# A change to a kernel

A Trainium2 kernel in raw Bass. Each change is traced through the code before it is run; then its result is given, and at the end why.

## The inputs

From the reference program:

~~~python
kernel_name = 'mk_gnn_resnorm_d2_gnn_r8_a703b8'
~~~

The reference program's inputs, by name, type and shape:

~~~text
x: float32 [6250, 160]
src: int32 [200000]
dst: int32 [200000]
edge_attr_16: float32 [200000, 16]
edge_attr_32: float32 [200000, 32]
edge_attr_4: float32 [200000, 4]
node_vec1: float32 [6250, 1]
L0_gnn_W1: float32 [64, 8, 64]
L0_gnn_W2: float32 [32, 8, 64]
L0_gnn_W3: float32 [64, 8, 32]
L0_gnn_W4: float32 [32, 8, 32]
L0_gnn_Wm: float32 [160, 160]
L0_gnn_bm: float32 [160]
L0_gnn_Wu: float32 [320, 160]
L0_gnn_bu: float32 [160]
L1_gnn_Wfc1: float32 [16, 64]
L1_gnn_Wfc2: float32 [64, 192]
L1_gnn_Wsc0: float32 [64, 64]
L1_gnn_Wsc1: float32 [32, 32]
L1_gnn_Wl1_0: float32 [64, 64]
L1_gnn_Wl1_1: float32 [32, 32]
L1_gnn_Wl2_s: float32 [96, 64]
L1_gnn_Wl2_v: float32 [96, 32]
L1_gnn_Wa: float32 [96, 1]
~~~

## The kernel

This version passes the check below. Parts that the changes do not touch are left out, as marked.

~~~python
import concourse.bass as bass
from concourse import mybir
from contextlib import ExitStack
import numpy as np
fp32 = mybir.dt.float32
bf16 = mybir.dt.bfloat16
i32 = mybir.dt.int32
ALU = mybir.AluOpType
ACT = mybir.ActivationFunctionType
AX = mybir.AxisListType
P = 128
N_NODES = 6250
# ... lines 13 to 15 left out
TILES = 1568
# ... lines 17 to 25 left out
VW = 8
EP = 16
EPOCHS = TILES // EP
MASK_PARTS = 4
MASK_TILES = EP // MASK_PARTS
BLOCKS = -(-TILES // P)
SRC_BUCKETS = -(-N_NODES // P)
# ... lines 33 to 40 left out
SPANC = TILES // SPANS
SPAN_PAIRS = SPANC // (2 * EP)
UNITS = SRC_BUCKETS // SPAN_PAIRS
FIRST_UNITS = (UNITS + 1) // 2
QUAD = 4
QUADS = TILES // QUAD
QUAD_EDGES = QUAD * P
# ... lines 48 to 54 left out
        self.name, self.shift, self.by_tile = name, shift, by_tile
# ... lines 56 to 70 left out
def alloc_rank(ctx, nc, g, banks, counts_only, stage="", beside=None):
    R = Rank()
    def sb(n, s, d=fp32):
        return ctx.enter_context(nc.sbuf_tensor(f"{stage}{g.name}_{n}", s, d))
    def sem(n):
        return nc.alloc_semaphore(name=f"{stage}{g.name}_{n}")
# ... lines 77 to 95 left out
        R.earlier = sb("earlier", [P, GROUPS, P], bf16)
        R.count = sb("count", [P, Q, 4, LO])
        R.fresh = sb("fresh", [P, Q, 4, LO])
        R.picked = sb("picked", [P, GROUPS, LO])
        R.pos_f = sb("pos_f", [P, TILES])
# ... lines 101 to 137 left out
        last = nc.vector.tensor_tensor(
            tile[:, par, :, :], R.digits[:, d, bass.ds(step * GROUPS, GROUPS)].unsqueeze(2).broadcast_to([P, GROUPS, size]),
            C["iota"][:, 0:size].unsqueeze(1).broadcast_to([P, GROUPS, size]), ALU.is_equal)
# ... lines 141 to 146 left out
        last = nc.tensor.matmul(R.ps_h[:, q, :, :], hi, lo, start=start and q == 0, stop=stop and q == Q - 1)
    return last
def rank_vector(nc, dve, g, R, C, node, s_node, rounds, counting=True, placing=True):
    done = [0]
    def link(ins):
        done[0] += 1
        ins.then_inc(R.s_dve, 1)
        dve.wait_ge(R.s_dve, done[0])
# ... lines 155 to 193 left out
            last = nc.vector.tensor_tensor(R.count[:, q, :, :], C["own_group"], small[:, 13, :].unsqueeze(1).broadcast_to([P, 4, LO]), ALU.mult)
# ... lines 195 to 199 left out
        first = done[0]
# ... lines 201 to 223 left out
        link(nc.vector.tensor_tensor_reduce(out=R.junk[:, 0:n], in0=R.mask[:, 0:n], in1=values, scale=1.0, scalar=0.0,
                                            op0=ALU.mult, op1=ALU.add, accum_out=out))
# ... lines 226 to 230 left out
            sum_below(R.s_row[:, :], R.ones[:, 0:g.buckets], C["tile_end"][:, c:c + 1], R.tile_last[:, c:c + 1])
# ... lines 232 to 273 left out
        link(nc.vector.tensor_tensor_reduce(out=R.junk[:, :], in0=R.mask[:, :], in1=ones, scale=1.0, scalar=0.0,
                                            op0=ALU.mult, op1=ALU.add, accum_out=R.vtab[:, 0, c:c + 1]))
        link(nc.vector.tensor_tensor_reduce(out=R.junk[:, :], in0=R.mask[:, :], in1=R.ds_row[:, :], scale=1.0, scalar=0.0,
                                            op0=ALU.mult, op1=ALU.add, accum_out=R.vtab[:, 1, c:c + 1]))
# ... lines 278 to 281 left out
def rank_tensor(nc, pe, g, R, C, counting=True, placing=True):
# ... lines 283 to 304 left out
            last = nc.tensor.transpose(R.ps_t[:, q, :], R.onehot_hi[:, par, 4 * q:4 * q + 4, :].rearrange("p g d -> p (g d)"), C["ident16"])
# ... lines 306 to 311 left out
            nc.tensor.matmul(R.ps_eq[:, b, 0:Q, :], C["ident16"], C["not_earlier"], start=True, stop=False)
# ... lines 313 to 338 left out
def rank_scalar(nc, act, g, R, C, D, placing=True):
# ... lines 340 to 384 left out
        "iota": np.tile(np.arange(P, dtype=np.float32), (P, 1)),
        "ident": np.eye(P, dtype=np.float32),
        "not_earlier": np.tile(-(k[:, None] >= k[None, :]).astype(np.float32), (1, Q)),
# ... lines 388 to 403 left out
            out["tile_end"] = (np.arange(P * g.tile_cols, dtype=np.float32) * P + (P - 1)).reshape(P, g.tile_cols)
# ... lines 405 to 407 left out
class Scatter:
    def __init__(self, ctx, nc, s_begun, name, width):
        self.name, self.width = name, width
        self.stage = ctx.enter_context(nc.sbuf_tensor(f"{name}_stage", [P, 2, CHUNK, width], fp32))
        self.place = ctx.enter_context(nc.sbuf_tensor(f"{name}_place", [P, 2, CHUNK], i32))
        self.s_in = [nc.alloc_semaphore(name=f"{name}_in{r}") for r in range(2)]
        self.s_out = [nc.alloc_semaphore(name=f"{name}_out{r}") for r in range(2)]
        self.s_begun = s_begun
        self.s_staged = nc.alloc_semaphore(name=f"{name}_staged")
def load_attributes(engine, S, parts, t, r, size=CHUNK):
# ... lines 418 to 450 left out
def load_rank_constants(nc, ctx, sem, A, ident, ident16, iota, first, stage=""):
    G0, G1 = A["groupings"]
    def sb(n, s, d=fp32):
        return ctx.enter_context(nc.sbuf_tensor(stage + n, s, d))
    iota16 = sb("iota16", [P, LO], bf16)
    if not first:
        not_earlier32 = sb("not_earlier32", [P, Q * P])
        not_earlier = sb("not_earlier", [P, Q * P], bf16)
        tile_end = sb("tile_end", [P, G0.tile_cols])
    if not first:
        own_group = sb("own_group", [P, 4, LO])
    sums = {n: sb(n, [P, P]) for n in (() if first else ("all_groups", "groups_before", "digits_before"))}
    visit_no = {g.name: sb("visit_" + g.name, [P, g.cols]) for g in (() if first else (G0, G1))}
    s_const, s_made = sem(stage + "s_const"), sem(stage + "s_made")
    consts = [] if first else [(own_group, A["own_group"].rearrange("p (g l) -> p g l", l=LO))]
    consts += [(sums[n], A[n]) for n in sums] + [(visit_no[n], A["visit_" + n]) for n in visit_no]
    consts += [(ident, A["ident"]), (iota, A["iota"])] if first else [(not_earlier32, A["not_earlier"]), (tile_end, A["tile_end"])]
    def load(sp):
        for tile, dram in consts:
            sp.dma_start(tile[:], dram).then_inc(s_const, 16)
    def make(dve):
        dve.wait_ge(s_const, 16 * len(consts))
        if first:
            nc.vector.tensor_copy(ident16[:, :], ident[:, :]).then_inc(s_made, 1)
# ... lines 475 to 490 stand in the diff
    VG = 4
# ... lines 492 to 501 left out
    with outer:
        def sb_in(ctx, stage=""):
            return lambda n, s, d=fp32: ctx.enter_context(nc.sbuf_tensor(stage + n, s, d))
        def ps_in(ctx, stage=""):
            return lambda n, s, d=fp32: ctx.enter_context(nc.psum_tensor(stage + n, s, d))
        def sem_in(ctx, stage=""):
            return lambda n: ctx.enter_context(nc.semaphore(stage + n))
        sb = sb_in(outer)
# ... lines 510 to 513 left out
        ident = sb("ident", [P, P])
        ident16 = sb("ident16", [P, P], bf16)
        iota = sb("iota", [P, P])
        out_of_order = sb("out_of_order", [1, 1], i32)
# ... lines 518 to 530 left out
        def edges_out_of_order(engine):
            return engine.value_load(out_of_order[0:1, 0:1], min_val=0, max_val=4 * SLOTS)
        with nc.cleanup_on_exit(), ExitStack() as ctx:
# ... lines 534 to 540 stand in the diff
            bucket = sb("bucket", [P, TILES], bf16)
            next_place = sb("next_place", [P, SRC_BUCKETS])
            base_i = sb("base_i", [1, EPOCHS], i32)
            neg_at = sb("neg_at", [P, TILES + 2 * EP], bf16)
# ... lines 545 to 567 left out
            def load_rows(sp, n, r):
                flat = rel_rows[bass.ds(n * EP, EP), :].rearrange("(o t) e -> o (t e)", o=1)
                sp.dma_start(rel_row[:, r, :], flat.broadcast_to([P, EP * P])).then_inc(s_rows[r], 16)
            def fill(engine, k):
                row = engine.value_load(fill_i[0:1, k:k + 1], min_val=0, max_val=(GROUPS_MAX - 1) * GROUP_ROWS)
                engine.dma_start(msgs[bass.ds(row, GROUP_ROWS), :].rearrange("(p h j) w -> p h (j w)", p=P, h=2),
                                 zeros[:, :].unsqueeze(1).broadcast_to([P, 2, 2 * MSG])).then_inc(s_filled, 16)
            with ExitStack() as pro:
# ... lines 576 to 595 stand in the diff
                before = sb("before", [P, P])
# ... lines 597 to 607 stand in the diff
                group_no = sb("group_no", [P, GROUPS_MAX])
                past = sb("past", [P, GROUPS_MAX])
                end_col = sb("end_col", [SRC_BUCKETS, 1])
                group_f = sb("group_f", [1, 2, GROUPS_MAX])
# ... lines 612 to 638 stand in the diff
                        for tile, dram in ((w_xy[0:64, 0:512], W1), (w_xy[0:64, 512:768], W3), (w_xy[64:96, 0:512], W2), (w_xy[64:96, 512:768], W4),
# ... lines 640 to 656 left out
                    def _(pool):
                        nc.gpsimd.memset(src_t[:, FULL, :], 0).then_inc(s_blank, 1)
                        nc.gpsimd.memset(dst_t[:, FULL, :], 0).then_inc(s_blank, 1)
                        nc.gpsimd.memset(zeros[:, :], 0.0).then_inc(s_made, 16)
                        nc.gpsimd.memset(stage[:, :, :, :], 1.0)
                    @block.vector
                    def _(dve):
                        nc.vector.memset(w_z[NV:2 * NV, :], 0.0)
                        nc.vector.memset(xz[NV:2 * NV, :], 0.0)
                        nc.vector.memset(ones16[:, :], 1.0).then_inc(s_made, 16)
                        nc.vector.memset(one[:, :], 1.0).then_inc(s_made, 16)
# ... lines 668 to 706 stand in the diff
                        nc.vector.tensor_copy(first_q[:, :], first_f[:, :, :].rearrange("o n (a v) -> o (n a) v", v=QUAD)[:, :, 0])
                        nc.vector.tensor_scalar(base_f[:, :], first_f[:, :, 0], float(NODE_ROWS - P), None, ALU.min).then_inc(s_base, 1)
# ... lines 709 to 723 stand in the diff
                            ins.then_inc(s_small, 1)
                            dve.wait_ge(s_small, done[0])
                        dve.wait_ge(s_counted, SRC_BUCKETS)
# ... lines 727 to 736 left out
                        link(nc.vector.tensor_scalar(next_place[:, :], small[:, 6, :], -1.0, None, ALU.add))
                        link(nc.vector.tensor_scalar(small[0:1, 7, :], small[0:1, 5, :], float(GROUP_ROWS), -float(GROUP_ROWS), ALU.mult, ALU.add))
                        nc.vector.tensor_copy(fill_i[:, :], small[0:1, 7, :]).then_inc(s_ends, 1)
# ... lines 740 to 768 stand in the diff
                        nc.vector.tensor_scalar(past[0:SRC_BUCKETS, :], group_no[0:SRC_BUCKETS, :], end_col[:, 0:1], None, ALU.is_ge).then_inc(s_past, 1)
                        nc.vector.tensor_scalar(group_f[0:1, 1, :], group_no[0:1, :], small[0:1, 5, SRC_BUCKETS - 1:SRC_BUCKETS], None, ALU.is_ge).then_inc(s_group, 1)
                        nc.vector.tensor_scalar(small[0:1, 7, 1:2], small[0:1, 5, SRC_BUCKETS - 1:SRC_BUCKETS], -1.0, None, ALU.add).then_inc(s_group, 1)
                        dve.wait_ge(s_group_ps, 1)
                        dve.wait_ge(s_group, 2)
                        nc.vector.tensor_tensor(group_f[0:1, 0, :], ps_n[0:1, 0:GROUPS_MAX], group_f[0:1, 1, :], ALU.add).then_inc(s_group, 1)
# ... lines 775 to 779 left out
                        nc.vector.tensor_scalar(small[0:1, 7, 2:3], small[0:1, 5, SRC_BUCKETS - 1:SRC_BUCKETS], float(GROUP_UNROLL - 1), None, ALU.add).then_inc(s_group, 1)
                        dve.wait_ge(s_group, 7)
                        nc.vector.tensor_copy(small_i[0:1, 0, 0:1], small[0:1, 7, 2:3]).then_inc(s_group, 1)
                        dve.wait_ge(s_group, 8)
# ... lines 784 to 796 stand in the diff
                        act.wait_ge(s_ends, 1)
                        act.wait_ge(s_made, 16 * 9)
                        for k in range(1, SRC_BUCKETS, 2):
                            fill(act, k)
                    @block.tensor
                    def _(pe):
                        def rows_of(tile, b):
                            rows = P if b < FULL else REST
                            return tile[0:rows, b, :], rows
                        pe.wait_ge(s_bucket_t, 1)
                        for b in range(BLOCKS):
                            cols, rows = rows_of(bucket_t, b)
# ... lines 809 to 811 left out
                        for k in range(SRC_BUCKETS):
                            pe.wait_ge(s_in, k + 1)
                            for b in range(BLOCKS):
                                rows = P if b < FULL else REST
# ... lines 816 to 818 left out
                        pe.wait_ge(s_local_t, 1)
                        pe.wait_ge(s_bucket, 1)
                        for b in range(BLOCKS):
# ... lines 822 to 829 stand in the diff
                        pe.wait_ge(s_neg, 1)
                        for c in range(SPANS):
                            if c:
                                pe.wait_ge(s_neg_at, c)
                            nc.tensor.matmul(ps_w[:, 0:SPANC], all_ones[0:1, :], neg_f[:, :, :].rearrange("o n k -> o (n k)")[:, c * SPANC:(c + 1) * SPANC],
                                             start=True, stop=True).then_inc(s_neg_ps, 1)
# ... lines 836 to 839 left out
            with ExitStack() as main:
# ... lines 841 to 847 left out
                eq = sb("eq2", [P, UNITS, SPANC], bf16)
                off = sb("off2", [P, FIRST_UNITS, SPANC], bf16)
                found = sb("found", [P, SPANC])
                place = sb("place", [P, 2, EP], i32)
                ps_y = [ps(f"ps_y{b}", [P, 512]) for b in range(3)]
                ps_m = [ps(f"ps_m{b}", [P, 512]) for b in range(4)]
                ps_at = ps("ps_at", [P, 512])
                s_blank_y = sem("blank_y")
                s_ones, s_eq, s_run, s_took, s_next = (sem(n) for n in ("ones2", "eq2", "run2", "took2", "next2"))
                s_fresh, s_kept, s_off = sem("fresh2"), sem("kept2"), sem("off2")
# ... lines 858 to 874 left out
                limit = spare[1][:, 2048:2048 + 2 * NODES_OUT].rearrange("o (a q) -> o a q", q=NODES_OUT)
# ... lines 876 to 881 stand in the diff
                    return flat.rearrange("p (b e) -> p b e", e=QUAD_EDGES)
# ... lines 883 to 886 left out
                with nc.Block(no_gpsimd_drain=True) as block:
                    @block.sync
# ... lines 889 to 894 stand in the diff
                                load_rows(sp, t * 2 + r, r)
# ... lines 896 to 907 left out
                    def _(pool):
                        for r in range(2):
                            nc.gpsimd.memset(by_node[:, r, :, :], 0.0).then_inc(s_blank_y, 1)
                        def scatter(t, r, first=False, last=False):
                            n = t * 2 + r
                            if not first:
                                pool.wait_ge(s_out[r], t * (16 * EP))
                                pool.sem_inc(s_begun, 1)
# ... lines 916 to 922 stand in the diff
                                pool.wait_ge(s_mev, n * PAIRS0 + (BANKS + g + 1))
# ... lines 924 to 938 left out
                    def _(dve):
# ... lines 940 to 942 left out
                        bits = eq[:, :, :].bitcast(mybir.dt.uint16)
# ... lines 944 to 946 left out
                        def places(t, at, key, fresh, s, lo, hi):
                            def count(i):
                                if i == 0 and at is not None:
                                    dve.wait_ge(s_took, t * UNITS)
                                    dve.wait_ge(s_next, t * UNITS)
                                    dve.wait_ge(s_kept, t)
                                elif i > 1 or (i and at is not None):
                                    dve.wait_ge(s_took, t * UNITS + (i - 1))
                                    dve.wait_ge(s_next, t * UNITS + (i - 1))
                                if i in (0, FIRST_UNITS):
                                    dve.wait_ge(s_eq, t * 2 + (1 if i == 0 else 2))
                                nc.vector.tensor_tensor_scan(ps_run[:, i % 2, :], ps_one.broadcast_to([P, SPANC]), eq[:, i, :],
                                                             next_place[:, bass.ds(key + i, 1)], ALU.mult, ALU.add).then_inc(s_run, 1)
                            def take(i):
                                if i:
                                    dve.wait_ge(s_took, t * UNITS + i)
                                dve.wait_ge(s_run, t * UNITS + (i + 1))
                                dve.sem_inc(s_begun, 1)
                                nc.vector.copy_predicated(found[:, :], bits[:, i, :], ps_run[:, i % 2, :]).then_inc(s_took, 1)
                                nc.vector.tensor_copy(next_place[:, bass.ds(key + i, 1)], ps_run[:, i % 2, SPANC - 1:SPANC]).then_inc(s_next, 1)
# ... lines 967 to 1015 left out
                        def quad_tables():
                            links = [0]
                            def link(ins):
                                links[0] += 1
                                ins.then_inc(s_quad, 1)
                                dve.wait_ge(s_quad, links[0])
                            src_i, dst_i = quads(nat), quads(flipped)
                            src_f, dst_f = (by_node[:, r, :, :].rearrange("p c w -> p (c w)")[:, 0:4 * QUAD_EDGES].rearrange("p (b e) -> p b e", e=QUAD_EDGES) for r in range(2))
                            parts = ((slice(0, P), slice(0, QB)), (slice(0, QR), slice(QB, QB + 1)))
                            dve.wait_ge(s_attr, EPOCHS * 3)
                            dve.wait_ge(s_src_q, 32)
# ... lines 1027 to 1032 stand in the diff
                            link(nc.vector.memset(one_row[:, :], 1.0))
# ... lines 1034 to 1045 left out
                            link(nc.vector.tensor_tensor(wide[:, 2, 0:QUADS - 1], first_q[:, 1:], first_q[:, 0:QUADS - 1], ALU.subtract))
                            link(nc.vector.tensor_scalar(wide[:, 2, QUADS - 1:QUADS], first_q[:, LAST_QUAD:LAST_QUAD + 1], -1.0, float(N_NODES - 1), ALU.mult, ALU.add))
# ... lines 1048 to 1054 stand in the diff
                            nc.vector.tensor_scalar(split_q[:, 0, :], ps_at[:, 0:QUADS], row_no[:, 0:1], None, ALU.is_le)
                            nc.vector.tensor_scalar(split_q[:, 1, :], ps_at[:, 0:QUADS], row_no[:, 0:1], None, ALU.is_gt)
# ... lines 1057 to 1080 left out
                    def _(act):
# ... lines 1082 to 1103 left out
                        def find(t, r, at, key):
# ... lines 1105 to 1174 left out
                    def _(pe):
# ... lines 1176 to 1185 left out
                        XS, XX, XY, XZ = slice(0, 64), slice(64, 96), slice(96, 128), slice(0, 32)
# ... lines 1187 to 1237 left out
                        for r in range(2):
                            epoch(EPOCHS // 2 - 1, r, ahead=False)
# ... lines 1240 to 1245 stand in the diff
                                if c:
# ... lines 1247 to 1257 left out
        REST = 64 + NV + 1
# ... lines 1259 to 1269 left out
        def ranks(ctx, sem):
            sb, ps = sb_in(ctx, "any_"), ps_in(ctx, "any_")
            C, load, make = load_rank_constants(nc, ctx, sem, A, ident, ident16, iota, False, "any_")
            src, dst = (acc_a[:, n * TILES:(n + 1) * TILES].bitcast(i32) for n in range(2))
            s_src, s_dst = sem("s_src"), sem("s_dst")
# ... lines 1275 to 1309 left out
        def buckets(ctx, sem):
# ... lines 1311 to 1328 left out
            rel = sb("rel", [P, 2, VG])
# ... lines 1330 to 1363 left out
            def sync(sp):
# ... lines 1365 to 1374 left out
                XS, XX, XY = slice(0, 64), slice(64, 96), slice(96, 128)
# ... lines 1376 to 1415 left out
                def link(ins):
                    done[0] += 1
                    ins.then_inc(s_dve, 1)
                    dve.wait_ge(s_dve, done[0])
# ... lines 1420 to 1589 left out
                def sem(n):
                    return nc.alloc_semaphore(name=n)
# ... lines 1592 to 1612 left out
                def load(engine, t, u):
                    n = t * GROUP_UNROLL + u
                    row = engine.value_load(group_row[0:1, bass.ds(n, 1)], min_val=0, max_val=(GROUPS_MAX - 1) * GROUP_ROWS)
                    engine.wait_ge(s_sum, n + 1)
                    engine.dma_start(rows_in[:, u % RINGZ, :, :], msgs[bass.ds(row, GROUP_ROWS), :].rearrange("(p j) w -> p j w", p=P)).then_inc(s_in[u % RINGZ], 16)
# ... lines 1618 to 1651 left out
                def _(pool):
                    nc.gpsimd.memset(acc[:, :, :], 0.0).then_inc(s_clear, 1)
                    nc.gpsimd.memset(w_rest[:, :], 0.0).then_inc(s_wzero, 1)
                    nc.gpsimd.memset(wn_a[:, :, :], 0.0).then_inc(s_wzero, 1)
                    nc.gpsimd.memset(wn_b[:, :, :], 0.0).then_inc(s_wzero, 1)
# ... lines 1657 to 1731 left out
            def _(sp):
                with sp.If(edges_out_of_order(sp) > 0):
                    meet(sp, s_meet, 1)
                    ranked.load(sp)
                    meet(sp, s_meet, 2)
                    ranked.sync(sp)
                    meet(sp, s_meet, 3)
                    summed.sync(sp)
            @block.gpsimd
            def _(pool):
                with pool.If(edges_out_of_order(pool) > 0):
                    meet(pool, s_meet, 1)
                    meet(pool, s_meet, 2)
                    ranked.gpsimd(pool)
                    meet(pool, s_meet, 3)
                    summed.gpsimd(pool)
            @block.vector
            def _(dve):
                with dve.If(edges_out_of_order(dve) > 0):
                    meet(dve, s_meet, 1)
                    ranked.make(dve)
                    meet(dve, s_meet, 2)
                    ranked.vector(dve)
                    meet(dve, s_meet, 3)
                    summed.vector(dve)
            @block.scalar
            def _(act):
                with act.If(edges_out_of_order(act) > 0):
                    meet(act, s_meet, 1)
                    meet(act, s_meet, 2)
                    ranked.scalar(act)
                    meet(act, s_meet, 3)
                    summed.scalar(act)
            @block.tensor
            def _(pe):
                with pe.If(edges_out_of_order(pe) > 0):
                    meet(pe, s_meet, 1)
                    meet(pe, s_meet, 2)
                    ranked.tensor(pe)
                    meet(pe, s_meet, 3)
                    summed.tensor(pe)
# ... lines 1773 to 1790 left out
            s_one, s_sum, s_u = (sem(n) for n in ("one", "sum", "u"))
# ... lines 1792 to 1799 left out
                def _(sp):
                    for c, part in enumerate(PARTS):
                        sp.dma_start(xt_a[:, part], A["xT"][0:P, part]).then_inc(s_xt[c], 16)
                        sp.dma_start(rest[0:NV, part], A["xT"][P:D0, part]).then_inc(s_xt[c], 16)
                    for i in range(NODE_TILES):
                        sp.wait_ge(s_fs, i + 1)
                        sp.dma_start(f_tab[cols(i), :], out_fs[:, i % FB, 0, :]).then_inc(s_st[i % FB], 16)
                        sp.wait_ge(s_base1, i + 1)
                        sp.dma_start(base_tab[cols(i), :], out_fs[:, i % FB, 1, :]).then_inc(s_st[i % FB], 16)
                    for b in range(FB):
                        sp.wait_ge(s_st[b], 32 * len(range(b, NODE_TILES, FB)))
# ... lines 1811 to 1934 left out
            rel = sb("rel", [P, 2, BATCH1])
# ... lines 1936 to 1941 left out
            run = sb("run", [P, 2, BATCH1, W1_])
# ... lines 1943 to 1956 left out
            s_run = sem("run")
# ... lines 1958 to 2237 left out
            base = sb("base", [P, 2, D0])
            count = sb("count", [P, 2, 4])
# ... lines 2240 to 2251 left out
            s_last = sem("last")
# ... lines 2253 to 2259 left out
                def load(t, h, first):
                    i = t * AHEAD + h
                    if not first:
                        engine.wait_ge(s_t, i - AHEAD + 1)
                    engine.wait_ge(s_last, 2)
                    for b in (2 * half, 2 * half + 1):
                        row = engine.value_load(last_i[0:1, bass.ds(i * 4 + b, 1)], min_val=0, max_val=G1.visits - 1)
                        engine.dma_start(cur[:, h, b, :], sums_tab[bass.ds(row, 1), :, :].rearrange("o p w -> p (o w)")).then_inc(s_cur[half][h], 16)
# ... lines 2268 to 2450 left out
                base = sb("base", [P, D0])
                made = sb("made", [P, OUT])
# ... lines 2453 to 2481 left out
                s_base, s_out, s_last_base = sem("base"), sem("out"), sem("last_base")
# ... lines 2483 to 2709 left out
                    def take(i, added, full=full):
                        slot = act.value_load(tile_slot[0:1, bass.ds(i, 1)], min_val=0, max_val=SLOTS_E - 4)
                        act.wait_ge(s_add, added)
                        act.sem_inc(s_begun, 1)
                        nc.scalar.copy(full[:, :, :], sums[:, bass.ds(slot, 4), :]).then_inc(s_full, 1)
# ... lines 2715 to 2865 left out
            def _(sp):
                with sp.If(edges_out_of_order(sp) > 0):
                    meet(sp, s_meet, 1)
                    edges.sync(sp)
                    meet(sp, s_meet, 2)
                    nodes.sync(sp)
            @block.gpsimd
            def _(pool):
                with pool.If(edges_out_of_order(pool) > 0):
                    meet(pool, s_meet, 1)
                    edges.gpsimd(pool)
                    meet(pool, s_meet, 2)
                    nodes.gpsimd(pool)
            @block.vector
            def _(dve):
                with dve.If(edges_out_of_order(dve) > 0):
                    meet(dve, s_meet, 1)
                    edges.vector(dve)
                    meet(dve, s_meet, 2)
                    nodes.vector(dve)
            @block.scalar
            def _(act):
                with act.If(edges_out_of_order(act) > 0):
                    meet(act, s_meet, 1)
                    edges.scalar(act)
                    meet(act, s_meet, 2)
                    nodes.scalar(act)
            @block.tensor
            def _(pe):
                with pe.If(edges_out_of_order(pe) > 0):
                    meet(pe, s_meet, 1)
                    edges.tensor(pe)
                    meet(pe, s_meet, 2)
                    nodes.tensor(pe)
# ... lines 2900 to 2910 left out
    def pad(v, rows, value=0):
# ... lines 2912 to 2951 left out
    f32, int32 = my.dt.float32, my.dt.int32
    A, given = {"groupings": (G0, G1)}, {}
# ... lines 2954 to 2956 left out
        A[n] = nc.dram_tensor("in_" + n, v.shape, my.dt.from_np(v.dtype), kind="ExternalInput").ap()
# ... lines 2958 to 2962 left out
    S = {"rec0": scratch("rec0", (SLOTS, 34)), "rec1": scratch("rec1", (SLOTS, 22)), "f": scratch("f", (NODE_ROWS, 160)),
         "base": scratch("base", (NODE_ROWS, 160)), "sums": scratch("sums", (G1.visits, P, 161)), "tables0": tables(G0), "tables1": tables(G1)}
# ... lines 2965 to 2971 left out
~~~

## The check

Each version is built for the chip and then run in the instruction-level simulator with its race detector on. The run must end, and the outputs must be finite and agree with the reference within bounds. A version can fail by a data race, a semaphore race, a deadlock, NaN or inf, wrong values, a read of memory that it has not written, or a refusal by the build. The simulator fills memory that was never written with NaN and refuses most reads of bytes that still belong to an earlier tile. The race detector takes semaphore waits and drains, with what follows from them, as order. Queue order serves between TensorE's matmuls and transposes, except in the row-tile case below; on another engine it does not order a compute instruction's write after an earlier compute instruction's read, whatever the distance. It also counts as data races, when nothing orders them, two engines on one PSUM bank and 32-partition quadrant, reads included; two matmuls from different row tiles of one tiling mode into one bank and quadrant; and two Pool instructions in which different Q7 cores both read or both write the same 16 partitions, the cores being counted from each operand's start partition. A wait on an engine's compute instruction covers its earlier compute instructions. Most reads of SBUF or PSUM bytes last written under another tensor's name are refused, padding included.

## Change 1, to the kernel above

~~~diff
--- before.py
+++ after.py
@@ -475,16 +475,8 @@
         else:
             nc.vector.tensor_copy(not_earlier[:, :], not_earlier32[:, :]).then_inc(s_made, 1)
         nc.vector.tensor_copy(iota16[:, :], iota[:, 0:LO]).then_inc(s_made, 1)
-    if first:
-        with nc.Block() as block:
-            @block.sync
-            def _(sp):
-                load(sp)
-            @block.vector
-            def _(dve):
-                make(dve)
     made = {"iota": iota16, "ident16": ident16[:, :], **{n: t[:, :] for n, t in sums.items()}, **{"visit_" + n: t for n, t in visit_no.items()}}
-    return made if first else ({**made, "own_group": own_group[:, :, :], "not_earlier": not_earlier[:, :], "tile_end": tile_end}, load, make)
+    return (made, load, make) if first else ({**made, "own_group": own_group[:, :, :], "not_earlier": not_earlier[:, :], "tile_end": tile_end}, load, make)
 def gnn_kernel(nc, A, out, scratch):
     D0 = 160
     NS, NV = 64, 32
@@ -534,7 +526,7 @@
             sb, ps = sb_in(ctx), ps_in(ctx)
             def sem(n):
                 return nc.alloc_semaphore(name=n)
-            C = load_rank_constants(nc, ctx, sem, A, ident, ident16, iota, True)
+            C, load_constants, make_constants = load_rank_constants(nc, ctx, sem, A, ident, ident16, iota, True)
             rel_row = sb("rel_row", [P, 2, EP * P], mybir.dt.uint8)
             pos_f = sb("pos_f", [P, TILES])
             loc = sb("loc", [P, TILES], bf16)
@@ -576,20 +568,17 @@
                 sb, ps = sb_in(pro), ps_in(pro)
                 FULL, REST = TILES // P, TILES % P
                 COLS = BLOCKS * P
-                dst = sb("dst", [P, TILES], i32)
-                next_dst = sb("next_dst", [P, TILES], i32)
-                falls = sb("falls", [P, TILES])
                 dst_t = sb("dst_t", [P, BLOCKS, P], i32)
                 src_t = sb("src_t", [P, BLOCKS, P], i32)
                 digit_t = sb("digit_t", [P, BLOCKS, P], i32)
                 bucket_t = sb("bucket_t", [P, BLOCKS, P], bf16)
                 local_t = sb("local_t", [P, BLOCKS, P], bf16)
                 in_t = sb("in_t", [P, 3, BLOCKS, P], bf16)
-                rel = sb("rel", [P, BLOCKS, P])
+                rel = sb("rel", [P, BLOCKS, P], mybir.dt.uint8)
                 rel_u8 = sb("rel_u8", [P, BLOCKS, P], mybir.dt.uint8)
                 first = sb("first", [P, BLOCKS])
-                rel_off = sb("rel_off", [P, BLOCKS, P])
-                eq = sb("eq", [P, 4, SPANC], bf16)
+                off = sb("off", [P, UNITS, SPANC], bf16)
+                eq = sb("eq", [P, SRC_BUCKETS, SPANC], bf16)
                 ones16 = sb("ones16", [P, SPANC], bf16)
                 one = sb("one", [P, 1])
                 all_ones = sb("all_ones", [P, P])
@@ -597,11 +586,7 @@
                 first_i = sb("first_i", [1, TILES], i32)
                 first_f = sb("first_f", [1, EPOCHS, EP])
                 neg_f = sb("neg_f", [1, EPOCHS, EP])
-                far = sb("far", [1, EPOCHS, EP])
                 base_f = sb("base_f", [1, EPOCHS])
-                n_far = sb("n_far", [1, 1])
-                n_bad = sb("n_bad", [P, 2])
-                bad = sb("bad", [P, 1])
                 small = sb("small", [P, 8, SRC_BUCKETS])
                 small_i = sb("small_i", [P, 2, SRC_BUCKETS], i32)
                 fill_i = sb("fill_i", [1, SRC_BUCKETS], i32)
@@ -612,27 +597,27 @@
                 ps_x = ps("ps_x", [P, 4, 512])
                 ps_n = ps("ps_n", [P, 512])
                 ps_w = ps("ps_w", [P, 512])
-                s_made, s_blank, s_dst, s_next, s_src_t, s_dst_t, s_first = (sem(n) for n in ("made", "blank", "dst", "next", "src_t", "dst_t", "first"))
+                s_made, s_blank, s_src_t, s_dst_t, s_first = (sem(n) for n in ("made", "blank", "src_t", "dst_t", "first"))
                 s_digit, s_bucket_t, s_local_t, s_in, s_counted = (sem(n) for n in ("digit", "bucket_t", "local_t", "in_t", "counted"))
                 s_bucket_ps, s_local_ps, s_bucket, s_local = (sem(n) for n in ("bucket_ps", "local_ps", "bucket", "local"))
-                s_rel, s_rel_u8, s_bad, s_bad_ps, s_order = (sem(n) for n in ("rel", "rel_u8", "bad", "bad_ps", "order"))
-                s_base, s_neg, s_far, s_neg_ps, s_neg_at = (sem(n) for n in ("base", "neg", "far", "neg_ps", "neg_at"))
+                s_rel, s_rel_u8 = sem("rel"), sem("rel_u8")
+                s_base, s_neg, s_neg_ps, s_neg_at = (sem(n) for n in ("base", "neg", "neg_ps", "neg_at"))
                 s_small, s_sums_ps, s_ends = (sem(n) for n in ("small", "sums_ps", "ends"))
-                s_eq, s_run, s_took, s_pos = (sem(n) for n in ("eq", "run", "took", "pos"))
+                s_off, s_eq, s_run, s_took = (sem(n) for n in ("off", "eq", "run", "took"))
                 s_end_ps, s_end, s_past, s_group_ps, s_group = (sem(n) for n in ("end_ps", "end", "past", "group_ps", "group"))
                 with nc.Block() as block:
                     @block.sync
                     def _(sp):
                         flat_dst, flat_src = (A[n].rearrange("p t -> (p t)") for n in ("dst", "src"))
-                        sp.wait_ge(s_blank, 2)
                         for tile, flat, s in ((src_t, flat_src, s_src_t), (dst_t, flat_dst, s_dst_t)):
                             sp.dma_start(tile[:, 0:FULL, :], flat[0:FULL * P * P].rearrange("(b p e) -> p b e", p=P, e=P)).then_inc(s, 16)
+                            if tile is src_t:
+                                load_constants(sp)
+                                sp.wait_ge(s_blank, 2)
                             sp.dma_start(tile[0:REST, FULL, :], flat[FULL * P * P:].rearrange("(p e) -> p e", e=P)).then_inc(s, 16)
                         sp.dma_start(before[:, :], A["before"]).then_inc(s_made, 16)
                         sp.dma_start(pos_f[:, TILES - PAD_TILES:], A["pad_place"]).then_inc(s_made, 16)
                         sp.dma_start(group_no[:, :], A["group_no"]).then_inc(s_made, 16)
-                        sp.dma_start(dst[:, :], A["dst"]).then_inc(s_dst, 16)
-                        sp.dma_start(next_dst[:, :], A["next_dst"]).then_inc(s_next, 16)
                         sp.dma_start(first_i[:, :], flat_dst.rearrange("(o t e) -> o t e", o=1, e=P)[:, :, 0], allow_slow_non_contiguous=True).then_inc(s_first, 16)
                         load_attributes(sp, 0)
                         W1, W2, W3, W4 = (A[n].rearrange("a b c -> a (b c)") for n in ("W1", "W2", "W3", "W4"))
@@ -668,39 +653,22 @@
                         nc.vector.memset(all_ones[:, :], 1.0).then_inc(s_made, 16)
                         nc.vector.memset(pos_f[:, 0:TILES - PAD_TILES], 0.0).then_inc(s_made, 16)
                         nc.vector.memset(neg_at[:, TILES:], 0.0).then_inc(s_made, 16)
+                        make_constants(dve)
                         dve.wait_ge(s_src_t, 32)
                         nc.vector.tensor_scalar(digit_t[:, :, :], src_t[:, :, :], 7, None, ALU.logical_shift_right).then_inc(s_digit, 1)
                         dve.wait_ge(s_digit, 1)
                         nc.vector.tensor_copy(bucket_t[:, :, :].rearrange("p b (j i) -> p b j i", j=4), digit_t[:, :, :].rearrange("p b (i j) -> p b j i", j=4)).then_inc(s_bucket_t, 1)
                         nc.vector.tensor_scalar(src_t[:, :, :], src_t[:, :, :], P - 1, None, ALU.bitwise_and).then_inc(s_digit, 1)
-                        dve.wait_ge(s_digit, 2)
-                        nc.vector.tensor_copy(local_t[:, :, :].rearrange("p b (j i) -> p b j i", j=4), src_t[:, :, :].rearrange("p b (i j) -> p b j i", j=4)).then_inc(s_local_t, 1)
                         dve.wait_ge(s_bucket_t, 1)
                         for k in range(SRC_BUCKETS):
                             if k >= 3:
                                 dve.wait_ge(s_counted, k - 2)
                             nc.vector.tensor_scalar(in_t[:, k % 3, :, :], bucket_t[:, :, :], float(k), None, ALU.is_equal).then_inc(s_in, 1)
-                        dve.wait_ge(s_dst, 16)
-                        dve.wait_ge(s_next, 16)
-                        nc.vector.tensor_tensor(falls[:, :], dst[:, :], next_dst[:, :], ALU.is_gt).then_inc(s_bad, 1)
                         dve.wait_ge(s_dst_t, 32)
-                        nc.vector.tensor_scalar(rel[:, :, :].rearrange("p b (j i) -> p b j i", j=4), dst_t[:, :, :].rearrange("p b (i j) -> p b j i", j=4),
-                                                float(N_NODES - 1), None, ALU.min).then_inc(s_rel, 1)
+                        nc.vector.tensor_scalar(first[:, :], dst_t[:, :, 0], float(N_NODES - 1), None, ALU.min).then_inc(s_rel, 1)
                         dve.wait_ge(s_rel, 1)
-                        nc.vector.tensor_copy(first[:, :], rel[:, :, 0]).then_inc(s_rel, 1)
-                        dve.wait_ge(s_bad, 1)
-                        nc.vector.tensor_reduce(n_bad[:, 0:1], falls[:, :], AX.X, ALU.add).then_inc(s_bad, 1)
-                        dve.wait_ge(s_rel, 2)
-                        nc.vector.tensor_tensor(rel[:, :, :], rel[:, :, :], first[:, :].unsqueeze(2).broadcast_to([P, BLOCKS, P]), ALU.subtract).then_inc(s_rel, 1)
-                        dve.wait_ge(s_rel, 3)
-                        off = rel_off[:, :, :]
-                        nc.vector.tensor_scalar(off, rel[:, :, :], 0.0, None, ALU.is_lt).then_inc(s_bad, 1)
-                        dve.wait_ge(s_bad, 3)
-                        nc.vector.scalar_tensor_tensor(off, rel[:, :, :], float(VW - 1), off, ALU.is_gt, ALU.add).then_inc(s_bad, 1)
-                        dve.wait_ge(s_bad, 4)
-                        nc.vector.tensor_reduce(n_bad[:, 1:2], off.rearrange("p b e -> p (b e)"), AX.X, ALU.add).then_inc(s_bad, 1)
-                        dve.wait_ge(s_bad, 5)
-                        nc.vector.tensor_tensor(bad[:, :], n_bad[:, 0:1], n_bad[:, 1:2], ALU.add).then_inc(s_bad, 1)
+                        nc.vector.scalar_tensor_tensor(rel[:, :, :], dst_t[:, :, :], float(N_NODES - 1), first[:, :].unsqueeze(2).broadcast_to([P, BLOCKS, P]),
+                                                       ALU.min, ALU.subtract).then_inc(s_rel, 1)
                         dve.wait_ge(s_first, 16)
                         nc.vector.tensor_scalar(first_f[:, :, :].rearrange("o n k -> o (n k)"), first_i[:, :], float(N_NODES - 1), None, ALU.min).then_inc(s_base, 1)
                         dve.wait_ge(s_base, 1)
@@ -709,15 +677,6 @@
                         dve.wait_ge(s_base, 2)
                         nc.vector.tensor_copy(base_i[:, :], base_f[:, :]).then_inc(s_base, 1)
                         nc.vector.tensor_tensor(neg_f[:, :, :], base_f[:, :].unsqueeze(2).broadcast_to([1, EPOCHS, EP]), first_f[:, :, :], ALU.subtract).then_inc(s_neg, 1)
-                        dve.wait_ge(s_neg, 1)
-                        nc.vector.tensor_scalar(far[:, :, :], neg_f[:, :, :], float(VW - P), None, ALU.is_lt).then_inc(s_far, 1)
-                        dve.wait_ge(s_far, 1)
-                        nc.vector.tensor_reduce(n_far[:, :], far[:, :, :].rearrange("o n k -> o (n k)"), AX.X, ALU.add).then_inc(s_far, 1)
-                        dve.wait_ge(s_bucket_ps, 1)
-                        nc.vector.tensor_copy(bucket[:, :], ps_x[:, :, :].rearrange("p a b -> p (a b)")[:, 0:TILES]).then_inc(s_bucket, 1)
-                        dve.wait_ge(s_bad_ps, 1)
-                        dve.wait_ge(s_far, 2)
-                        nc.vector.tensor_tensor(out_of_order[:, :], ps_n[0:1, 511:512], n_far[:, :], ALU.add).then_inc(s_order, 1)
                         done = [0]
                         def link(ins):
                             done[0] += 1
@@ -740,29 +699,24 @@
                         dve.wait_ge(s_made, 16 * 9)
                         dve.wait_ge(s_bucket, 1)
                         dve.wait_ge(s_local, 1)
-                        n = [0]
                         bits = eq[:, :, :].bitcast(mybir.dt.uint16)
-                        last = SRC_BUCKETS
-                        def find(u):
+                        def count(u):
                             if u >= 4:
                                 dve.wait_ge(s_took, 2 * (u - 4) + 2)
-                            nc.vector.tensor_scalar(eq[:, u % 4, :], bucket[:, 0:SPANC], float(u), None, ALU.is_equal).then_inc(s_eq, 1)
-                        def count(u):
-                            dve.wait_ge(s_eq, u + 1)
-                            nc.vector.tensor_tensor_scan(ps_x[:, u % 4, 0:SPANC], ones16[:, :], eq[:, u % 4, :], next_place[:, u:u + 1], ALU.mult, ALU.add).then_inc(s_run, 1)
+                            if u % UNITS == 0:
+                                dve.wait_ge(s_eq, u // UNITS + 1)
+                            nc.vector.tensor_tensor_scan(ps_x[:, u % 4, 0:SPANC], ones16[:, :], eq[:, u, :], next_place[:, u:u + 1], ALU.mult, ALU.add).then_inc(s_run, 1)
                         def take(u):
                             dve.wait_ge(s_run, u + 1)
                             if u:
                                 dve.wait_ge(s_took, 2 * u - 1)
-                            nc.vector.copy_predicated(pos_f[:, 0:SPANC], bits[:, u % 4, :], ps_x[:, u % 4, 0:SPANC]).then_inc(s_took, 1)
+                            nc.vector.copy_predicated(pos_f[:, 0:SPANC], bits[:, u, :], ps_x[:, u % 4, 0:SPANC]).then_inc(s_took, 1)
                             nc.vector.tensor_copy(next_place[:, u:u + 1], ps_x[:, u % 4, SPANC - 1:SPANC]).then_inc(s_took, 1)
-                        for u in range(last + 2):
-                            if u < last:
-                                find(u)
-                            if 1 <= u < last + 1:
-                                count(u - 1)
-                            if u >= 2:
-                                take(u - 2)
+                        for u in range(SRC_BUCKETS + 1):
+                            if u < SRC_BUCKETS:
+                                count(u)
+                            if u:
+                                take(u - 1)
                         dve.wait_ge(s_end_ps, 1)
                         nc.vector.tensor_copy(end_col[:, :], ps_n[0:SRC_BUCKETS, 200:201]).then_inc(s_end, 1)
                         dve.wait_ge(s_end, 1)
@@ -784,13 +738,30 @@
                         nc.vector.tensor_scalar(group_rounds[:, :], small_i[0:1, 0, 0:1], GROUP_UNROLL.bit_length() - 1, None, ALU.logical_shift_right).then_inc(s_group, 1)
                     @block.scalar
                     def _(act):
+                        act.wait_ge(s_bucket_ps, 1)
+                        nc.scalar.copy(bucket[:, :], ps_x[:, :, :].rearrange("p a b -> p (a b)")[:, 0:TILES]).then_inc(s_bucket, 1)
+                        act.wait_ge(s_digit, 2)
+                        nc.scalar.copy(local_t[:, :, :].rearrange("p b (j i) -> p b j i", j=4), src_t[:, :, :].rearrange("p b (i j) -> p b j i", j=4)).then_inc(s_local_t, 1)
+                        act.wait_ge(s_bucket, 1)
+                        def find(c):
+                            if c:
+                                act.wait_ge(s_eq, c)
+                            for u in range(UNITS):
+                                k = c * UNITS + u
+                                nc.scalar.activation(off[:, u, :], bucket[:, 0:SPANC], ACT.Abs, bias=iota[:, k:k + 1], scale=-1.0).then_inc(s_off, 1)
+                            act.wait_ge(s_off, (c + 1) * UNITS)
+                            nc.scalar.activation(eq[:, c * UNITS:(c + 1) * UNITS, :], off[:, :, :], ACT.Relu, bias=1.0, scale=-1.0).then_inc(s_eq, 1)
+                        for c in range(2):
+                            find(c)
                         act.wait_ge(s_local_ps, 1)
                         nc.scalar.copy(loc[:, :], ps_x[:, :, :].rearrange("p a b -> p (a b)")[:, 0:TILES]).then_inc(s_local, 1)
-                        act.wait_ge(s_rel, 3)
-                        nc.scalar.copy(rel_u8[:, :, :], rel[:, :, :]).then_inc(s_rel_u8, 1)
+                        act.wait_ge(s_rel, 2)
+                        nc.scalar.copy(rel_u8[:, :, :].rearrange("p b (j i) -> p b j i", j=4), rel[:, :, :].rearrange("p b (i j) -> p b j i", j=4)).then_inc(s_rel_u8, 1)
                         act.wait_ge(s_rel_u8, 1)
                         act.dma_start(rel_rows[0:FULL * P, :].rearrange("(b p) e -> p b e", p=P), rel_u8[:, 0:FULL, :]).then_inc(s_rows_out, 16)
                         act.dma_start(rel_rows[FULL * P:, :], rel_u8[0:REST, FULL, :]).then_inc(s_rows_out, 16)
+                        for c in range(2, SRC_BUCKETS // UNITS):
+                            find(c)
                         for c in range(SPANS):
                             act.wait_ge(s_neg_ps, c + 1)
                             nc.scalar.copy(neg_at[:, c * SPANC:(c + 1) * SPANC], ps_w[:, 0:SPANC]).then_inc(s_neg_at, 1)
@@ -822,8 +793,6 @@
                             cols, rows = rows_of(local_t, b)
                             last = nc.tensor.matmul(ps_x[:, b // 4, b % 4 * P:b % 4 * P + rows], cols, ident16[0:rows, 0:rows], start=True, stop=True)
                         last.then_inc(s_local_ps, 1)
-                        pe.wait_ge(s_bad, 6)
-                        nc.tensor.matmul(ps_n[0:1, 511:512], bad[:, :], one[:, :], start=True, stop=True).then_inc(s_bad_ps, 1)
                         pe.wait_ge(s_small, 1)
                         nc.tensor.matmul(ps_n[:, 64:64 + SRC_BUCKETS], all_ones[:, :], small[:, 0, :], start=True, stop=True)
                         nc.tensor.matmul(ps_n[:, 64 + SRC_BUCKETS:64 + 2 * SRC_BUCKETS], before[:, :], small[:, 0, :], start=True, stop=True).then_inc(s_sums_ps, 1)
@@ -876,6 +845,10 @@
                 n_wide = spare[1][:, 2560:2564]
                 s_src_q, s_dst_q, s_quad, s_flat_q, s_quad_ps, s_row_ps, s_wide = (sem(n) for n in ("src_q", "dst_q", "quad", "flat_q", "quad_ps", "row_ps", "wide"))
                 s_tabs = sem("tabs")
+                next_q = sb("next_q", [P, QUAD], i32)
+                n_bad = sb("n_bad", [P, 8])
+                ends_q = sb("ends_q", [P, 2, QUAD, QUAD])
+                s_next_q, s_bad_q, s_bad_ps = sem("next_q"), sem("bad_q"), sem("bad_ps")
                 QB, QR = QUADS // P, QUADS % P
                 def quads(tile):
                     flat = tile[:, :, :].rearrange("p a b -> p (a b)").bitcast(i32)
@@ -889,6 +862,9 @@
                     def _(sp):
                         sp.wait_ge(s_flip, 1)
                         load_attributes(sp, 1)
+                        ends = A["next_dst"].rearrange("p t -> (p t)").rearrange("(q e) -> q e", e=QUAD_EDGES)
+                        sp.dma_start(next_q[:, 0:QB], ends[0:QB * P, :].rearrange("(b p) e -> p b e", p=P)[:, :, QUAD_EDGES - 1], allow_slow_non_contiguous=True).then_inc(s_next_q, 16)
+                        sp.dma_start(next_q[0:QR, QB:QB + 1], ends[QB * P:, QUAD_EDGES - 1:], allow_slow_non_contiguous=True).then_inc(s_next_q, 16)
                         with sp.Fori(1, EPOCHS // 2) as t:
                             for r in range(2):
                                 sp.wait_ge(s_mask, t * 2 + (r - 1))
@@ -916,7 +892,9 @@
                             pool.wait_ge(s_place, n + 1)
                             pool.wait_ge(s_loc, n + 1)
                             for g in range(PAIRS0):
-                                if g == 0:
+                                if first and r == 0:
+                                    pass
+                                elif g == 0:
                                     pool.wait_ge(s_msg, n * PAIRS0 + 2 * PAIRS0)
                                 elif g == HALF0 and not last:
                                     pool.wait_ge(s_msg, n * PAIRS0 + 2 * PAIRS0 + HALF0)
@@ -1027,6 +1005,23 @@
                             for rows, b in parts:
                                 nc.vector.tensor_copy(src_f[rows, b, :], src_i[rows, b, :]).then_inc(s_flat_q, 1)
                             dve.wait_ge(s_dst_q, 32)
+                            dve.wait_ge(s_next_q, 32)
+                            link(nc.vector.memset(n_bad[:, :], 0.0))
+                            link(nc.vector.memset(n_bad[:, 5:6], 1.0))
+                            for c, (rows, b) in enumerate(parts):
+                                last = QUAD_EDGES - 1
+                                link(nc.vector.tensor_tensor(dst_f[rows, b, 0:last], dst_i[rows, b, 0:last], dst_i[rows, b, 1:], ALU.is_gt))
+                                link(nc.vector.tensor_tensor(dst_f[rows, b, last], dst_i[rows, b, last], next_q[rows, b], ALU.is_gt))
+                                link(nc.vector.tensor_reduce(n_bad[rows, c:c + 1], dst_f[rows, b, :], AX.XY, ALU.add))
+                                by_tile = dst_i[rows, b, :].rearrange("p b (v e) -> p b v e", e=P)
+                                for side, e in enumerate((0, P - 1)):
+                                    link(nc.vector.tensor_scalar(ends_q[rows, side, b, :], by_tile[:, :, :, e], float(N_NODES - 1), None, ALU.min))
+                                link(nc.vector.tensor_tensor(ends_q[rows, 0, b, :], ends_q[rows, 1, b, :], ends_q[rows, 0, b, :], ALU.subtract))
+                                link(nc.vector.tensor_scalar(ends_q[rows, 0, b, :], ends_q[rows, 0, b, :], float(VW - 1), None, ALU.is_gt))
+                                link(nc.vector.tensor_reduce(n_bad[rows, 2 + c:3 + c], ends_q[rows, 0, b, :], AX.XY, ALU.add))
+                            nc.vector.tensor_reduce(n_bad[:, 4:5], n_bad[:, 0:4], AX.X, ALU.add).then_inc(s_bad_q, 1)
+                            link(nc.vector.tensor_reduce(n_bad[0:1, 6:7], neg_at[0:1, 0:TILES], AX.X, ALU.min))
+                            link(nc.vector.tensor_scalar(n_bad[0:1, 6:7], n_bad[0:1, 6:7], float(VW - P), None, ALU.is_lt))
                             for rows, b in parts:
                                 link(nc.vector.tensor_scalar(dst_i[rows, b, :], dst_i[rows, b, :], 31, None, ALU.bitwise_and))
                                 nc.vector.tensor_copy(dst_f[rows, b, :], dst_i[rows, b, :]).then_inc(s_flat_q, 1)
@@ -1048,7 +1043,9 @@
                             link(nc.vector.tensor_scalar(wide[:, 2, :], wide[:, 2, :], 31.0, None, ALU.is_gt))
                             link(nc.vector.tensor_reduce(n_wide[:, 2:3], wide[:, 2, :], AX.X, ALU.add))
                             link(nc.vector.tensor_reduce(n_wide[:, 3:4], n_wide[:, 0:3], AX.X, ALU.add))
-                            link(nc.vector.tensor_tensor(out_of_order[:, :], out_of_order[:, :], n_wide[:, 3:4], ALU.add))
+                            link(nc.vector.tensor_tensor(n_wide[:, 3:4], n_wide[:, 3:4], n_bad[0:1, 6:7], ALU.add))
+                            dve.wait_ge(s_bad_ps, 1)
+                            link(nc.vector.tensor_tensor(out_of_order[:, :], ps_at[0:1, 511:512], n_wide[:, 3:4], ALU.add))
                             link(nc.vector.tensor_scalar(n_wide[:, 0:1], out_of_order[:, :], 1.0, float(SLOTS_E), ALU.min, ALU.mult))
                             nc.vector.tensor_scalar(slot_q[:, :, :], node_q[:, 2:4, :], n_wide[:, 0:1], None, ALU.max)
                             dve.wait_ge(s_row_ps, 1)
@@ -1240,6 +1237,9 @@
                         pe.wait_ge(s_mev, EPOCHS * PAIRS0 + BANKS)
                         for c in range(2):
                             flat = by_node[:, c, :, :].rearrange("p c w -> p (c w)")[:, 0:4 * QUAD_EDGES].rearrange("p (b e) -> p b e", e=QUAD_EDGES)
+                            if c:
+                                pe.wait_ge(s_bad_q, 1)
+                                nc.tensor.matmul(ps_at[0:1, 511:512], n_bad[:, 4:5], n_bad[:, 5:6], start=True, stop=True).then_inc(s_bad_ps, 1)
                             for b in range(QB + 1):
                                 rows = P if b < QB else QR
                                 pe.wait_ge(s_flat_q, c * 2 + (1 if b < QB else 2))
~~~

### Trace

1. Hunks in order.
- `load_rank_constants`: own Block for `first` removed; returns `load`, `make` (`s_const`, its `s_made`, `ident`, `ident16`, `iota`, `iota16`).
- Call site unpacks three values.
- Prologue tiles: `dst`, `next_dst`, `falls`, `rel_off`, `far`, `n_far`, `n_bad`, `bad` dropped; `rel` uint8; `off` [P,7,SPANC], `eq` [P,49,SPANC] bf16.
- Semaphores pruned, `s_off` added; sync loads constants after the first `src_t` DMA, `s_blank` wait moved.
- Vector: `make_constants`; order checks removed; `rel` in one instruction; `local_t`, `bucket` copies leave.
- `count`/`take` loop without `find`.
- Scalar: `bucket`, `local_t`, `find`, permuted `rel_u8`.
- Tensor: `bad` matmul removed.
- Main: `next_q`, `n_bad`, `ends_q`, three semaphores; two DMAs; Pool skips `s_msg` waits for n=0; checks in `quad_tables`; `out_of_order` from `ps_at[0:1, 511:512]`; new matmul.

2. Numbers. FULL=12, REST=32, BLOCKS=13, SRC_BUCKETS=49, EPOCHS=98, QUADS=392, QB=3, QR=8. SPANS is left out; `SRC_BUCKETS // UNITS` chunks covering 49 fit UNITS=7, SPANC=224, SPANS=7. Space: `eq` 49·224·2=21952 B and `off` 3136 B added; removed 3·6272 + 6656 + 6272 + 4992 + 1792 B. The prologue shrinks.

3. Constants. Who orders `ident16` before TensorE? `make` waits `s_const` 32, then copies `ident16`; the later Vector `tensor_copy(bucket_t...)` increments `s_bucket_t`, and `pe.wait_ge(s_bucket_t, 1)` covers the earlier Vector instruction. Scalar reads `iota` as bias after `act.wait_ge(s_bucket_ps, 1)`, which follows PE's wait, hence `s_const`. Names: `sem(stage + "s_made")` gives "s_made", the prologue uses "made"; distinct. Later blocks follow the block end. Ordered.

4. `s_blank`. Pool clears `[:, FULL, :]`; the first `src_t` DMA writes `0:FULL`, disjoint. The wait for 2 stands before both tail DMAs. Closed by `sp.wait_ge(s_blank, 2)`.

5. `src_t`. The in-place `bitwise_and` follows `dve.wait_ge(s_digit, 1)`, raising `s_digit` to 2; Scalar reads after `act.wait_ge(s_digit, 2)`. int32 to bf16 of values below 128 is exact; four-dimensional patterns on both sides. PE waits `s_local_t`.

6. `ps_x`. Scalar reads after `s_bucket_ps`, increments `s_bucket`; PE overwrites after `pe.wait_ge(s_bucket, 1)`; Scalar reads again after `s_local_ps`; Vector scans into `ps_x` after `s_local` 1. Any cycle? `find(0)`, `find(1)` wait only on Scalar's own semaphores. Vector needs `s_eq` 3..7 from `find(2..6)`, behind `s_local_ps` and `s_rel` 2; `s_rel` is raised before the Vector loop. None.

7. `find`. c=0: `s_off` 1..7, wait 7, `s_eq`=1. c=1: `wait_ge(s_eq, 1)` orders the rewrite of `off` after the Relu read; wait 14. c=6: k=42..48, wait 49, `s_eq`=7. Value: |k−bucket|, then relu(1−that) is 1 or 0, provided the table returns these exactly; nonzero bits only on a match. `count(0)` waits 1, `count(7)` waits 2, `count(42)` waits 7. Order count0, count1, take0, …, count48, take47, take48. `count(4)` waits `s_took` 2, freeing bank 0; `count(48)` waits 90, reached after take44. `eq` slices are never reused. Counts agree.

8. `rel`. min(dst,6249)−first in uint8, unpermuted; element 0 of a tile is the same in both orders, and Scalar's copy applies the old `(i j)`→`(j i)` permutation. `s_rel` reaches 2, Scalar waits 2. Padding rows are zero from the memsets. Out-of-range differences arise only for unordered input or tiles that span too many nodes, whose results the fallback replaces.

9. Removed waits. `s_neg` (Vector reading `neg_f`): reader gone, PE keeps its own wait. `s_bucket_ps`: moved to Scalar. `s_bad_ps`: it ordered PE's write of `ps_n` column 511 before Vector's read; the remaining `ps_n` read sits behind `dve.wait_ge(s_counted, SRC_BUCKETS)`, and the sums matmul behind `s_small`. `base_f` read by `neg_f` follows `s_base` 2. `out_of_order` is now first written in `quad_tables`; the printed readers `edges_out_of_order` come in later blocks; lines 1057–1237 are left out.

10. Pool scatter, n=0. The skipped waits are `s_msg` ≥ 2·PAIRS0 and above; the offset suggests a credit for ring reuse or an initial offset. The `s_mev` wait remains for the same g. What `s_msg` counts and where it is raised is left out, so whether it ordered a read for n=0 cannot be shown.

11. New checks. `dst_f` is `by_node[:, 1]`, overwritten by `is_gt` results at the place where the old code wrote it, slightly earlier, after the same `s_attr` and `s_dst_q` waits. `next_q` part 0: [128,3]; part 1: rows 0..7, column 3; exactly the DMA'd elements, `s_next_q` 32. Both last dims of the DMAs are single elements under `allow_slow_non_contiguous`. `ends_q` is written before read, same rows. `n_bad` is memset first; every step is linked. The unlinked reduce into `n_bad[:, 4:5]` follows the linked memsets and is covered by the next link. `dst_i` is masked in place only after linked reads. `neg_at` holds small integers, exact in bf16; its columns 0..TILES were written in the prologue. The last two SBUF inputs `n_wide`, `n_bad[0:1]` both appear to start at partition 0, as `out_of_order` did with `n_wide`.

12. `ps_at` bank, TensorE side. The new matmul writes column 511, quadrant 0, K=128, `start=True`, at c=1 after `s_bad_q`. The Trainium skill, PSUM — Partial Sum Buffer, states that such a matmul clears written-bits over the bank and quadrant but leaves data. It stands between the c=0 and c=1 passes; if those passes use `ps_at` in groups per c, nothing open is cleared. Their destination (lines 1246–1257) is left out. Earlier Vector or Scalar use of `ps_at` in the epochs precedes `pe.wait_ge(s_mev, ...)` or `s_bad_q` only as far as unseen lines say.

13. `ps_at` bank, Vector side. New read: `tensor_tensor(out_of_order, ps_at[0:1, 511:512], ...)` after `dve.wait_ge(s_bad_ps, 1)` only. The passing code reads `ps_at[:, 0:QUADS]` after `dve.wait_ge(s_row_ps, 1)`, which stands three instructions later. So a TensorE matmul writes `ps_at[:, 0:392]` on all partitions and raises `s_row_ps`. Is it ordered against the new read? It cannot precede the `s_bad_ps` matmul unless issued before the c loop, and its operand appears to be a quad table made on Vector in lines 1034–1045 with `one_row`, after `s_bad_q`. It likely comes after the `s_bad_ps` matmul, and then waiting on `s_bad_ps` does not cover it. A TensorE wait for `s_quad` past the new read would order it, yet the diff adds no such TensorE wait, and the old code had no PSUM read there. A wait on `s_quad_ps` in the left-out lines covers only matmuls up to that increment, and a separate `s_row_ps` wait afterwards indicates a later one. The same page says two engines on one bank and quadrant collide even at disjoint columns: columns 0..391 and 511 share the bank, partition 0 is in quadrant 0.

14. Weighing. The prologue closes on printed waits; no operand shown breaks a rule. The unordered pair is the Vector read of `ps_at` column 511 against the row matmul raising `s_row_ps`; its placement rests partly on lines left out, which could order it. The dropped `s_msg` waits are a second possible race. The forecast is a data race on the `ps_at` bank.

Verdict before the run: it fails with a data race (chance of passing: 40 in 100).

### Result

The version failed with a data race.

~~~text
PsumBankConflict: PSUM bank conflict (core 0): PE WRITE(ps_at) and the earlier DVE READ(ps_at) both use PSUM bank 7, partitions 0-31, and nothing orders them: the earlier instruction is DVE instruction #2493 and engine PE is only synchronized with DVE instructions through #2477.
Prior Instruction I-3640 : DVE TensorTensor wait:S[bad_ps]>=1 out=[dt.int32@out_of_order_set:[[1, 1], [1, 1]]] in=[dt.float32@ps_at_set+511:[[512, 1], [1, 1]], dt.float32@by_node_set+9731:[[10240, 1], [1, 1]]] op=AluOpType.add  update:S[quad]++1
Current Instruction I-5223 :  PE Matmult wait:S[flat_q]>=5 out=[dt.float32@ps_at_set:[[512, 128], [1, 392]]] in=[dt.float32@by_node_set+2176:[[10240, 1], [1, 392]], dt.float32@by_node_set+2048:[[10240, 1], [1, 128]]] start_tensor_calc=True stop_tensor_calc=True tile_size=(32, 128) tile_position=(0, 0)  update:S[row_ps]++1
~~~

## Trying a fix

Step 13 found it: Vector's `out_of_order` read of `ps_at+511` (#2493) races the row matmul raising `row_ps`, whose `flat_q>=5` orders Vector only through #2477. The read must follow that matmul: waiting on `s_row_ps` first needs no left-out line; column 511 keeps its data.

~~~diff
--- before.py
+++ after.py
@@ -1046,4 +1046,5 @@
                             link(nc.vector.tensor_tensor(n_wide[:, 3:4], n_wide[:, 3:4], n_bad[0:1, 6:7], ALU.add))
                             dve.wait_ge(s_bad_ps, 1)
+                            dve.wait_ge(s_row_ps, 1)
                             link(nc.vector.tensor_tensor(out_of_order[:, :], ps_at[0:1, 511:512], n_wide[:, 3:4], ALU.add))
                             link(nc.vector.tensor_scalar(n_wide[:, 0:1], out_of_order[:, :], 1.0, float(SLOTS_E), ALU.min, ALU.mult))
~~~

The read then follows the row matmul. No cycle arises: that matmul needs Vector only through #2477, before the new wait. Its `start=True` clears written-bits, not column 511; the prologue likewise reads `ps_x` columns after later starts in their banks. No space or count changes, and the later `s_row_ps` wait is merely redundant. A hidden fault after this point, in left-out readers or the dropped `s_msg` waits, is the remaining risk. Chance of passing: 82 in 100.

The patched version passed the check.

The run confirms that the added wait closes the conflict without a deadlock; it does not test the dropped `s_msg` waits on a chip, where the patched version was not run. The patch cures the fault and keeps the change: the read and the two Vector instructions after it, up to the later wait, now stand behind the row matmul. The try says that it needs no left-out line, but the row matmul's own line is left out and is known here only from the message. The later `dve.wait_ge(s_row_ps, 1)` is now redundant. The try's "must follow" is too strong, since the rule asks only for an order. An untested alternative reads column 511 before the copies that raise `s_flat_q` for `c=1`; whether TensorE reaches the `s_bad_ps` matmul by then rests partly on lines left out.

## Why change 1 failed

The deciding rule is in the check and in the Trainium skill, PSUM — Partial Sum Buffer: two engines may not use one bank and quadrant at once, even at disjoint columns. Before the change the count sat in `ps_n`, and the printed Vector reads of `ps_at[:, 0:QUADS]` stood behind `dve.wait_ge(s_row_ps, 1)`.

On a chip (not run): if the two overlap, that page gives `PSUM_COLLISION`, status 1004, and likely a wrong `out_of_order`.

The trace in hindsight. Step 13 decided it. It inferred the row matmul's place, and that no wait of it reaches the read, with its lines left out; the message confirms the missing order and gives the matmul's wait, which step 13 did not name. Step 2 guessed UNITS=7 and SPANC=224, and steps 6 and 7 rest on that. Step 9 is wrong to speak of one remaining `ps_n` read: two are printed, of column 200 and of columns `0:GROUPS_MAX`, and they wait for `s_end_ps` and `s_group_ps`. Step 11's exact `neg_at` holds only while the differences stay within 256, which unordered input need not keep; rounding beyond that cannot cross the limit `VW - P`, which is -120. Steps 9, 10 and 12 left doubts on unprinted lines. The second suspicion, the skipped `s_msg` waits of step 10, stands in the patched version, as does the late first write of `out_of_order` (step 9); the simulator reports neither. Step 12's matmul stays in `ps_at` in the patched version, which reads its column after the row matmul has cleared the bank's written-bits; that version passes, in line with the rule that the data stays.

To carry over. When a change parks a small result in a spare column of a PSUM tile already in use, list every access to that bank and quadrant and, where the engines differ or two matmuls come from different row tiles of one tiling mode, find the wait or drain that orders it, before or after, against the new write and the new read. A wait on the new value's own producer does not cover later matmuls into the same bank.
